# A change to a kernel

A Trainium2 kernel in raw Bass. Each change is traced through the code before it is run; then its result is given, and at the end why.

## The inputs

From the reference program:

~~~python
kernel_name = 'mk_gnn_preln_d4_gnn_r64_c1bc0d'
~~~

The reference program's inputs, by name, type and shape:

~~~text
x: float32 [100000, 128]
src: int32 [25000]
dst: int32 [25000]
edge_attr_128: float32 [25000, 128]
edge_type_9: int32 [25000]
L0_gnn_W_neigh1: float32 [128, 128]
L0_gnn_W_self1: float32 [128, 128]
L0_gnn_b_self1: float32 [128]
L0_gnn_W_neigh2: float32 [128, 128]
L0_gnn_W_self2: float32 [128, 128]
L0_gnn_b_self2: float32 [128]
L0_gnn_W_neigh3: float32 [128, 128]
L0_gnn_W_self3: float32 [128, 128]
L0_gnn_b_self3: float32 [128]
L1_gnn_W_O: float32 [128, 128]
L1_gnn_b_O: float32 [128]
L1_gnn_W_I: float32 [128, 128]
L1_gnn_b_I: float32 [128]
L1_gnn_W_S: float32 [128, 128]
L1_gnn_b_S: float32 [128]
L1_gnn_gamma: float32 [128]
L1_gnn_beta: float32 [128]
L2_gnn_W_msg: float32 [128, 128]
L2_gnn_b_msg: float32 [128]
L2_gnn_edge_embed: float32 [9, 128]
L2_gnn_W_ih: float32 [384, 128]
L2_gnn_W_hh: float32 [384, 128]
L2_gnn_b_ih: float32 [384]
L2_gnn_b_hh: float32 [384]
L3_gnn_W: float32 [128, 128]
L3_gnn_b: float32 [128]
~~~

## The kernel

This version passes the check below. Parts that the changes do not touch are left out, as marked.

~~~python
from contextlib import ExitStack
import concourse.bass as bass
# ... lines 3 to 8 stand in the diff
AX = mybir.AxisListType
D = 128
TILE = 4
ROWS = TILE * 128
EP = 125
EG = TILE * EP
LN_EPS = 1e-5
TYPES = 9
CHUNKS = 4
def sweep(eng, first, n, last, body, unroll=4, back=3, ahead=3, special=1):
    together(eng, [(first, n, last, special, body)], unroll, back, ahead)
def together(eng, parts, unroll=4, back=3, ahead=3):
# ... lines 21 to 23 left out
        for first, n, last, _, body in parts:
# ... lines 25 to 35 left out
def slot_value(g, s, slots=4):
    return (g - s) * (16 // slots) + 16
class Net:
    def __init__(self, nc, ctx, N, E):
        self.nc, self.ctx, self.N, self.E = nc, ctx, N, E
    def sb(self, name, shape, dt=F32):
        return self.ctx.enter_context(self.nc.sbuf_tensor(name, shape, dt))
    def sem(self, name):
        return self.ctx.enter_context(self.nc.semaphore(name))
# ... lines 45 to 47 left out
    def wait(self, eng, sem, value):
        if isinstance(value, int):
            eng.wait_ge(sem, value)
        else:
            self.hold(eng, sem, value)
    def sems(self, name, n):
        return [self.sem(f"{name}{k}") for k in range(n)]
# ... lines 55 to 70 left out
def load_weights(nc, m, a):
# ... lines 72 to 86 left out
    m.col = {name: m.COL[:, k:k + 1] for k, (name, _, _) in enumerate(cols)}
    for k, name in enumerate(["b_r", "b_z", "eps"]):
        m.col[name] = m.COL[:, 17 + k:18 + k]
    m.b3row = m.sb("b3row", [128, D])
    m.ident = m.sb("ident", [128, 128])
# ... lines 92 to 104 left out
    rest = [early.enter_context(nc.sbuf_tensor(f"embed_rest{k}", [TYPES, D], F32)) for k in range(3)]
# ... lines 106 to 108 left out
    s_t, s_c, s_b = m.sem("w_turned"), m.sem("w_copied"), m.sem("w_gate_bias")
# ... lines 110 to 163 left out
class Phase:
    def __init__(self, m, name):
        self.m, self.name, self.stack, self.used, self.padded = m, name, ExitStack(), [], []
    def sb(self, name, shape, dt=F32):
        return self.stack.enter_context(self.m.nc.sbuf_tensor(f"{self.name}_{name}", shape, dt))
    def slots(self, name, shape, dt=F32, count=4):
        return [self.sb(f"{name}_{k}", shape, dt) for k in range(count)]
    def sem(self, name):
        self.used.append(self.m.nc.alloc_semaphore(f"{self.name}_{name}"))
        return self.used[-1]
    def sems(self, name, count=4):
        return [self.sem(f"{name}_{k}") for k in range(count)]
# ... lines 176 to 181 left out
class Flow:
    def __init__(self, eng, has, m=None):
        self.eng, self.has, self.m = eng, has, m
    def wait(self, sem, value):
        if self.m is None or isinstance(value, int):
            self.eng.wait_ge(sem, value)
        else:
            self.m.hold(self.eng, sem, value)
    def after(self, sem, g):
        if self.has(g):
# ... lines 192 to 204 stand in the diff
    with nc.Block() as block:
        @block.vector
# ... lines 207 to 210 left out
def edge_rows(table, i):
    return table[bass.ds(i * ROWS, ROWS), :].rearrange("(c p) f -> p c f", p=128)
def attr_rows(m, i):
# ... lines 214 to 222 stand in the diff
        x_dram = a["x"]
        sb, groups = P.sb, -(-N // ROWS)
        last_chunk = first_group + n == groups
        x = [sb(f"x{k}", [128, TILE, D]) for k in range(8)]
        n1 = [sb(f"n1_{k}", [128, TILE, D]) for k in range(2)]
        n2 = [sb(f"n2_{k}", [128, TILE, D]) for k in range(2)]
        h0T = [sb(f"h0T{k}", [128, ROWS]) for k in range(2)]
# ... lines 230 to 236 stand in the diff
        rs = [sb(f"rs{k}", [128, 8]) for k in range(2)]
# ... lines 238 to 251 stand in the diff
            def body(i, u, has):
                if has(i + 5):
                    if has(i - 3):
                        sp.wait_ge(s_n1, i - 2)
                        sp.wait_ge(s_x1, i - 2)
# ... lines 257 to 284 stand in the diff
                    for j in range(TILE):
                        last = nc.vector.bn_stats(st[p][:, 4 + j, :], x[w][:, j, :])
                    last.then_inc(s_stx, 1)
                    m.wait(dve, s_stx, i + 3)
# ... lines 289 to 298 stand in the diff
                    dve.wait_ge(s_dv, 2 * (i + 2) + 2)
                if has(i + 1):
                    if has(i - 1):
                        dve.wait_ge(s_T1, i)
                    for j in range(TILE):
# ... lines 304 to 316 stand in the diff
            def setup():
                nc.vector.memset(mv[0][:], 1.0).then_inc(s_dv, 1)
                nc.vector.memset(mv[1][:], 1.0).then_inc(s_dv, 1)
                dve.wait_ge(s_dv, 2)
            setup()
            return START, n, LAST, 1, body
        def scalar(act):
            def evac(out, in_, func, ready, g, sem, **kw):
# ... lines 325 to 364 stand in the diff
            def body(i, u, has):
                p, q = u % 2, (u + 1) % 2
                if has(i):
                    pe.wait_ge(s_n1, i + 1)
                    if has(i - 1):
                        pe.wait_ge(s_h0, i)
# ... lines 371 to 376 stand in the diff
                        pe.wait_ge(s_x1, i - 1)
                    nc.tensor.matmul(pC[:], m.ones16[:], m.b3parts[:], start=True, stop=False, skip_group_check=True)
                    for j in range(TILE):
# ... lines 380 to 410 stand in the diff
           gpsimd_end=None):
# ... lines 412 to 422 stand in the diff
            if sync_once:
                sync_once(sp)
# ... lines 425 to 444 left out
def order_edges(nc, m, a):
    E = m.E
# ... lines 447 to 453 left out
    m.edge["ea"] = nc.dram_tensor("sorted_edge_attr", [E + 128 - EP, D], F32, kind="Internal").ap()
    m.ea_copied = 16 * (COPIES + 1)
    m.s_ea = m.nc.alloc_semaphore("edge_attr_copied")
    with Phase(m, "order") as P:
# ... lines 458 to 460 left out
        s_d, s_v, s_t, s_c = P.sem("keys"), P.sem("dve"), P.sem("pe"), P.sem("copied")
# ... lines 462 to 494 left out
        part, rank, rank_i = P.sb("rank_parts", [EP, 6]), P.sb("rank", [EP, T]), P.sb("rank_i", [EP, T], I32)
        idx = P.sb("idx", [EP, TILE], I32)
# ... lines 497 to 500 left out
        with nc.Block() as block:
# ... lines 502 to 516 left out
            def _(dve):
                with dve.If(unsorted > 0):
# ... lines 519 to 526 left out
                    with dve.Fori(0, T) as t:
                        tc = bass.ds(t, 1)
                        own = by_column[:, :, tc].rearrange("q p o -> q (p o)")
# ... lines 530 to 541 left out
            def _(pool):
                with pool.If(unsorted > 0):
# ... lines 544 to 548 left out
                    with pool.Fori(0, n) as i:
                        nc.gpsimd.memset(idx[:], 0).then_inc(s_w, 1)
                        m.hold(pool, s_w, i * 2 + 1)
                        nc.gpsimd.tensor_copy(idx[:], rank_i[:, bass.ds(i * TILE, TILE)]).then_inc(s_a, 1)
                        for k in tables:
                            nc.gpsimd.tensor_copy(word[k][:], cols[k][:, bass.ds(i * TILE, TILE)]).then_inc(s_a, 1)
                        m.hold(pool, s_a, i * 4 + 5)
                        m.hold(pool, s_e, i * 16 + 16)
                        for c in range(TILE):
                            to = bass.IndirectOffsetOnAxis(ap=idx[:, c:c + 1], axis=0)
                            for k, table in tables.items():
                                pool.indirect_dma_start(out=table, out_offset=to, in_=word[k][:, c:c + 1], in_offset=None).then_inc(s_o, 16)
                            pool.indirect_dma_start(out=m.edge["ea"], out_offset=to, in_=ea[:, c, :], in_offset=None).then_inc(s_o, 16)
                        m.hold(pool, s_o, i * 256 + 256)
                        nc.gpsimd.memset(idx[:], 0).then_inc(s_w, 1)
                        m.hold(pool, s_w, i * 2 + 2)
def edges_setup(nc, m, a):
    N, E = m.N, m.E
# ... lines 567 to 573 stand in the diff
    m.inv_d = m.sb("inverse_degree_dst", [128, T])
    m.inv_s = m.sb("inverse_degree_src", [128, T])
# ... lines 576 to 580 left out
    m.before = m.sb("before", [EP, TILE, EG])
# ... lines 582 to 590 left out
    m.VT = nc.dram_tensor("values", [T * 128, D], F32, kind="Internal").ap()
# ... lines 592 to 604 left out
    def sb(name, shape, dt=F32):
        return keep.enter_context(nc.sbuf_tensor("es_" + name, shape, dt))
# ... lines 607 to 619 left out
    ccorr, before = m.ccorr, m.before
# ... lines 621 to 623 left out
    posf, epos = sb("posf", [128, T]), sb("epos", [EP, T])
    tb = sb("tb", [EP, T])
    lo_i, hi_i = sb("lo_i", [EP, T], I32), sb("hi_i", [EP, T], I32)
    lo_f, hi_f = sb("lo_f", [EP, T]), sb("hi_f", [EP, T])
# ... lines 628 to 635 stand in the diff
    s_ld = m.sem("es_ld")
    s_p, s_v, s_t, s_st = m.sem("es_pool"), m.sem("es_dve"), m.sem("es_pe"), m.sem("es_out")
# ... lines 638 to 641 left out
    c_pos = [sb(f"c_pos{k}", [128, TILE]) for k in range(4)]
    with nc.Block() as block:
        @block.sync
        def _(sp):
# ... lines 646 to 654 left out
            for c in range(2):
                for k, table in ((0, m.KD), (1, m.KS), (2, m.KT)):
                    sp.dma_start(table[c * TC:(c + 1) * TC, :], rf[k][c][:]).then_inc(s_st, 16)
# ... lines 658 to 681 left out
        def _(dve):
# ... lines 683 to 754 left out
            nc.vector.scalar_tensor_tensor(t3[:], dlo_f[:], float(NH), dhi_f[:], ALU.mult, ALU.add).then_inc(s_v, 1)
# ... lines 756 to 758 left out
            nc.vector.tensor_scalar(i_position[0:EP], t2[:], 1.0, None, ALU.add).then_inc(s_v, 1)
        @block.tensor
        def _(pe):
# ... lines 762 to 768 left out
            for c in range(2):
                cs = slice(c * TC, (c + 1) * TC)
                for k, (mask, cnt) in enumerate(((m.M1, lcnt), (m.M2, hcnt))):
# ... lines 772 to 774 left out
            pe.wait_ge(s_v, 38)
            for k, rows in enumerate((rf[0], rf[1], notfirst, ccr, ish, ist)):
# ... lines 777 to 783 stand in the diff
        def _(dve):
            def body(i, u, has):
                f = Flow(dve, has)
                p = u % 2
# ... lines 788 to 796 stand in the diff
                nc.vector.tensor_scalar(hist[:, h, :], m.bank[h][:, 0:NH], 1.0, None, ALU.max).then_inc(s_c, 1)
            dve.wait_ge(s_c, 2)
            nc.vector.reciprocal(nodes[:, :, :, 0], hist[:]).then_inc(s_c, 1)
        @block.tensor
        def _(pe):
            def body(i, u, has):
# ... lines 803 to 805 left out
                for c in range(TILE):
                    first = isinstance(i, int) and i == 0 and c == 0
                    end = isinstance(i, int) and i == n - 1 and c == TILE - 1
                    for h in range(2):
                        last = nc.tensor.matmul(m.bank[h][:, 0:NH], oh_lo[p][:, c, h * 128:(h + 1) * 128], oh_hi[p][:, c, :],
                                                start=first, stop=end, skip_group_check=True)
                last.then_inc(s_hm, 1)
            sweep(pe, 0, n, n - 1, body, back=4, ahead=0, special=1)
    with Phase(m, "positions") as P:
        s_ext, s_pi, s_pg = P.sem("rows_125_126"), P.sem("idx"), P.sems("stored")
        def store_positions(pool):
            def body(i, u, has):
                if isinstance(i, int) and i == 0:
# ... lines 819 to 832 stand in the diff
            sp.dma_start(m.kext[EP:EP + 1, :], m.kext[0:1, :]).then_inc(s_ext, 16)
            sp.dma_start(m.kext[EP + 1:EP + 2, :], m.kext[EP - 1:EP, :]).then_inc(s_ext, 16)
        beside(nc, m, a, P, 0, gpsimd=store_positions, gpsimd_end=lambda pool: finish(pool, s_pg, n, 64), sync_once=fill,
               sync_end=lambda sp: sp.wait_ge(s_ext, 16 * 3))
    with Phase(m, "lookup") as P:
        s_i2, s_lk, s_cp, s_f = P.sem("idx"), P.sems("got"), P.sem("copied"), P.sem("table_rows")
        got = P.slots("row", [128, TILE, 2])
        def look_up(pool):
            def body(i, u, has):
                f = Flow(pool, has, m)
                f.after(s_cp, i - 4)
                gather(nc, pool, f, i_row, c_dst, s_i2, i, u, NODES, got, s_lk)
            return 0, n, n - 1, 0, body
        def copy(dve):
            def body(i, u, has):
                if has(i - 1):
                    v = (u - 1) % 4
                    f = Flow(dve, has)
                    f.landed(s_lk, i - 1, v, 64)
                    nc.vector.tensor_copy(tb[:, bass.ds((i - 1) * TILE, TILE)], got[v][0:EP, :, 1])
                    nc.vector.tensor_copy(m.inv_s[0:EP, bass.ds((i - 1) * TILE, TILE)], got[v][0:EP, :, 0]).then_inc(s_cp, 1)
# ... lines 854 to 861 left out
            nc.vector.tensor_tensor(m.i_tb[0:EP], total[:], epos[:], ALU.add).then_inc(s_f, 1)
# ... lines 863 to 873 stand in the diff
    if add:
        f.landed(landed, i - 1, u - 1, 64)
    for c in range(TILE):
        pool.indirect_dma_start(out=table, out_offset=bass.IndirectOffsetOnAxis(ap=idx[u][:, c:c + 1], axis=0),
                                in_=rows[u][:, c, :], in_offset=None, bounds_check=table.shape[0] - 1, oob_is_err=False,
# ... lines 879 to 883 left out
def first_last_sums(nc, m, V, i):
    for c in range(TILE):
        last = nc.tensor.matmul(m.bank[7][:, bass.ds((i * TILE + c) * 2, 2)], V[0:EP, c, :],
                                m.ind[0:EP, bass.ds(i * TILE + c, 1), :].rearrange("p a k -> p (a k)"),
                                start=True, stop=True, skip_group_check=True)
    return last
def share_segments(nc, m, name):
    TC, T = m.TC, m.T
    with Phase(m, name) as P:
        HL = P.sb("first_last", [128, 2, T])
        X = [[P.sb(f"rows{k}{c}", [TC, D]) for c in range(2)] for k in range(2)]
        R = [[P.sb(f"shared{k}{c}", [TC, D]) for c in range(2)] for k in range(2)]
        s_hl, s_t, s_x, s_m, s_r, s_out = (P.sem(k) for k in ("hl", "turned", "rows", "summed", "shared", "out"))
        with nc.Block() as block:
# ... lines 898 to 923 left out
            def _(sp):
                table = m.VT.rearrange("(t p) f -> t p f", p=128)
# ... lines 926 to 931 left out
    def __init__(self, nc, m, P, tiles, name="ln"):
        self.nc, self.m, self.tiles = nc, m, tiles
        self.st = P.slots(name + "_st", [128, tiles, 6])
        self.mv = P.slots(name + "_mv", [128, tiles, 2])
        self.sd = P.slots(name + "_sd", [128, tiles])
        self.rs = P.slots(name + "_rs", [128, tiles])
        self.nb = P.slots(name + "_nb", [128, tiles])
        self.s_st, self.s_mv, self.s_sd, self.s_rs, self.s_nb = (P.sem(f"{name}_{k}") for k in ("st", "mv", "sd", "rs", "nb"))
    def stats(self, dve, f, i, v, rows, np_=EP):
# ... lines 941 to 959 left out
    def relu(self, out, rows, v, first=0, np_=EP):
# ... lines 961 to 973 left out
        a1T, a2T = P.slots("a1T", [128, EG]), P.slots("a2T", [128, EG])
# ... lines 975 to 979 left out
        s_kr, s_sr, s_c, s_fin, s_ext = P.sems("krow"), P.sems("srow"), P.sem("counts"), P.sem("finish"), P.sem("ext")
        s_is, s_id, s_gs, s_gd = P.sem("idx_s"), P.sem("idx_d"), P.sems("got_src"), P.sems("got_dst")
        s_xo, s_vo, s_ho, s_1o, s_2o = (P.sems(k) for k in ("xd_out", "v_out", "hd_out", "a1_out", "a2_out"))
        s_h, s_T, s_hsT, s_hdT, s_hl = (P.sem(k) for k in ("h", "T", "hsT", "hdT", "firstlast"))
        s_m1, s_a1T, s_m2, s_a2T, s_b1, s_a1, s_b2, s_a2 = (P.sem(k) for k in ("m1", "a1T", "m2", "a2T", "b1", "a1", "b2", "a2"))
        bS, bD, b1, b2, r1, r2 = m.bank[0:6]
# ... lines 986 to 989 left out
                def body(i, u, has):
                    f = Flow(pool, has, m)
                    f.after(s_h, i - 4)
                    f.landed(s_xo, i - 4, u)
                    gather(nc, pool, f, m.i_src, idx_s, s_is, i, u, a["x"], xs_whole, s_gs)
                    gather(nc, pool, f, m.i_dst, idx_d, s_id, i, u, a["x"], xd_whole, s_gd)
# ... lines 996 to 1151 left out
def selectors(nc, m, f, i, u, krow, S, s_k, s_sel, s_agg, mean=True):
# ... lines 1153 to 1167 left out
        last = nc.tensor.matmul(bank[:, cs], V[u][0:EP + 2, c, :], S[u][:, cs], start=True, stop=True)
    last.then_inc(s_agg, 1)
def layer(nc, m, k, H_in, H_out, table):
    n = m.T // TILE
    with Phase(m, f"B{k}") as P:
        V, krow, S = P.slots("V", [128, TILE, D]), P.slots("krow", [128, EG]), P.slots("S", [EP + 2, EG])
        h, agg, o = P.slots("h", [128, EG]), P.slots("agg", [128, EG]), P.slots("o", [128, EG])
        rows_whole, rows = edge_slots(P, "rows")
        s_V, s_k, s_h, s_oo, s_ro = (P.sems(x) for x in ("V", "k", "h", "o_out", "rows_out"))
        s_sel, s_agg, s_ac, s_m, s_o, s_T, s_r = (P.sem(x) for x in ("sel", "agg", "aggcopy", "m", "o", "T", "r"))
        clear_pads(nc, P)
        with nc.Block() as block:
# ... lines 1180 to 1200 left out
                def body(i, u, has):
                    f = Flow(dve, has)
                    if has(i + 1):
                        selectors(nc, m, f, i + 1, (u + 1) % 4, krow, S, s_k, s_sel, s_agg)
                    if has(i - 2):
                        v = (u - 2) % 4
                        f.after(s_T, i - 2)
                        f.landed(s_ro, i - 6, v)
                        nc.vector.tensor_copy(rows[v][:], m.bank[4 + v % 2][0:EP, :].rearrange("p (c f) -> p c f", c=TILE)).then_inc(s_r, 1)
# ... lines 1210 to 1226 left out
            def _(pe):
                def body(i, u, has):
# ... lines 1229 to 1239 left out
                    if has(i - 2):
# ... lines 1241 to 1243 left out
                        for c in range(TILE):
                            last = nc.tensor.transpose(m.bank[4 + v % 2][0:EP, c * D:(c + 1) * D], o[v][:, c * EP:(c + 1) * EP], m.ident[:])
                        last.then_inc(s_T, 1)
                sweep(pe, 0, n, n + 1, body, back=4, ahead=0, special=0)
def take(nc, m, a, k, table, chunk):
# ... lines 1249 to 1268 stand in the diff
        def tensor(pe):
            def body(i, u, has):
# ... lines 1271 to 1277 stand in the diff
def third_layer(nc, m, a):
    n = m.T // TILE
    with Phase(m, "B3") as P:
        V, krow, S = P.slots("V", [128, TILE, D]), P.slots("krow", [128, EG]), P.slots("S", [EP + 2, EG])
# ... lines 1282 to 1285 left out
        idx = P.slots("idx", [128, TILE], I32)
        ln = Norm(nc, m, P, TILE)
        s_V, s_k, s_h, s_x, s_ho, s_To, s_sc = (P.sems(x) for x in ("V", "k", "h", "x", "h1_out", "h1T_out", "x1_out"))
        s_sel, s_agg, s_ac, s_m, s_xb, s_x1, s_h1, s_T, s_hT, s_i = \
            (P.sem(x) for x in ("sel", "agg", "aggcopy", "m", "xb", "x1", "h1", "T", "h1T", "idx"))
        clear_pads(nc, P)
        with nc.Block() as block:
            @block.sync
            def _(sp):
                def load(f, i, u):
                    sum_loads(sp, m, f, i, u, V, krow, s_V, s_k, s_sel, s_agg)
                    f.after(s_m, i - 4)
                    sp.dma_start(h[u][:], turned(m.HDa, i)).then_inc(s_h[u], 16)
# ... lines 1299 to 1316 left out
                def body(i, u, has):
                    if has(i - 3):
                        f = Flow(pool, has, m)
                        f.after(s_x1, i - 3)
                        f.landed(s_sc, i - 7, u + 1, 64)
                        scatter(nc, pool, f, m.i_dst2f, idx, s_i, i - 3, (u - 3) % 4, m.XH, x1_whole, s_sc)
# ... lines 1323 to 1397 left out
        idx, h = P.slots("idx", [128, TILE], I32), P.slots("h", [EP, TILE, D])
        x_whole, x = gathered(P, "x")
        V_whole, V, ea_whole, ea = edge_slots(P, "V", "ea")
        ln = Norm(nc, m, P, TILE)
        s_i, s_h, s_v, s_hl = (P.sem(k) for k in ("idx", "h", "v", "firstlast"))
        s_g, s_e, s_vo = (P.sems(k) for k in ("got", "ea", "v_out"))
# ... lines 1404 to 1407 left out
                def body(i, u, has):
                    f = Flow(pool, has, m)
                    f.after(s_h, i - 4)
                    gather(nc, pool, f, m.i_src2, idx, s_i, i, u, m.XH, x_whole, s_g)
# ... lines 1412 to 1417 left out
                def body(i, u, has):
                    f = Flow(sp, has)
                    if has(i + 3):
                        load(f, i + 3, (u + 3) % 4)
                    if has(i - 3):
                        v = (u - 3) % 4
                        f.after(s_v, i - 3)
                        sp.dma_start(value_tiles(m, i - 3), V_whole[v][:]).then_inc(s_vo[v], 16)
# ... lines 1426 to 1447 left out
                def body(i, u, has):
                    f = Flow(act, has)
                    if has(i):
                        ln.root(f, i, u)
                    if has(i - 1):
                        v = (u - 1) % 4
                        f.after(ln.s_nb, i - 1)
                        f.after(s_v, i - 5)
                        ln.relu(h[v], [x[v][:, c, :] for c in range(TILE)], v).then_inc(s_h, 1)
# ... lines 1457 to 1459 left out
                def body(i, u, has):
                    f = Flow(pe, has)
                    f.after(s_v, i)
                    first_last_sums(nc, m, V[u], i).then_inc(s_hl, 1)
# ... lines 1464 to 1468 left out
        V, krow, S = P.slots("V", [128, TILE, D]), P.slots("krow", [128, EG]), P.slots("S", [EP + 2, EG])
        h, agg = P.slots("h", [128, EG]), P.slots("agg", [128, EG])
        g_whole, g = edge_slots(P, "g")
        idx = P.slots("idx", [128, TILE], I32)
        s_V, s_k, s_h, s_sc = (P.sems(x) for x in ("V", "k", "h", "g_out"))
        s_sel, s_agg, s_ac, s_m, s_g, s_i = (P.sem(x) for x in ("sel", "agg", "aggcopy", "m", "g", "idx"))
# ... lines 1475 to 1478 left out
                def body(i, u, has):
                    f = Flow(sp, has)
                    sum_loads(sp, m, f, i, u, V, krow, s_V, s_k, s_sel, s_agg)
                    f.after(s_m, i - 4)
                    sp.dma_start(h[u][:], turned(m.HDb, i)).then_inc(s_h[u], 16)
# ... lines 1484 to 1486 left out
                def body(i, u, has):
                    f = Flow(pool, has, m)
                    f.after(s_g, i)
                    f.landed(s_sc, i - 4, u, 64)
                    scatter(nc, pool, f, m.i_dst2f1, idx, s_i, i, u, m.XH, g_whole, s_sc)
# ... lines 1492 to 1495 left out
                def body(i, u, has):
                    f = Flow(dve, has)
                    if has(i - 1):
                        v = (u - 1) % 4
                        f.after(s_agg, i - 1)
                        f.after(s_m, i - 5)
                        nc.vector.tensor_copy(agg[v][:], m.bank[v % 2][:, 0:EG]).then_inc(s_ac, 1)
                    if has(i + 1):
                        selectors(nc, m, f, i + 1, (u + 1) % 4, krow, S, s_k, s_sel, s_agg)
# ... lines 1505 to 1507 left out
                def body(i, u, has):
                    f = Flow(act, has)
                    f.after(s_m, i)
                    f.landed(s_sc, i - 4, u, 64)
                    nc.scalar.activation(g[u][:], m.bank[2 + u % 2][0:EP, :].rearrange("p (c f) -> p c f", c=TILE), ACT.Copy,
                                         scale=1.0 / 3.0).then_inc(s_g, 1)
# ... lines 1514 to 1528 left out
                            nc.tensor.matmul(o, h[v][:, cs], m.w["S"], start=True, stop=False)
# ... lines 1530 to 1532 left out
def add_to_src(nc, m, name, load, table, index, weight=None):
# ... lines 1534 to 1541 left out
        idx = P.slots("idx", [128, TILE], I32)
        s_l, s_e, s_k, s_sc = (P.sems(x) for x in ("r", "ea", "k", "out"))
        s_v, s_eq, s_m, s_sT, s_w, s_o, s_i = (P.sem(x) for x in ("val", "eq", "m", "sumT", "w", "o", "idx"))
# ... lines 1545 to 1620 left out
                def body(i, u, has):
                    f = Flow(pool, has, m)
                    f.after(s_o, i)
                    f.landed(s_sc, i - 4, u, 64)
                    scatter(nc, pool, f, index, idx, s_i, i, u, table, out_whole, s_sc, add=True)
# ... lines 1626 to 1628 left out
    N = m.N
    n = -(-N // ROWS)
    with Phase(m, "BN") as P:
        g, st = P.slots("g", [128, TILE, D]), P.sb("stats", [128, n * 6])
# ... lines 1633 to 1641 left out
                def body(i, u, has):
                    f = Flow(sp, has)
                    f.after(s_T, i - 4)
                    rows, q = rows_of(i)
                    sp.dma_start(g[u][0:q], rows).then_inc(s_in[u], 16)
# ... lines 1647 to 1649 left out
                def body(i, u, has):
                    f = Flow(pe, has)
                    f.landed(s_in, i, u)
                    f.after(s_s, i - 4)
                    q = rows_of(i)[1]
                    for j in range(TILE):
                        last = nc.tensor.transpose(m.bank[u][:, j * q:(j + 1) * q], g[u][0:q, j, :], m.ident[0:q, 0:q])
                    last.then_inc(s_T, 1)
# ... lines 1658 to 1665 left out
                def body(i, u, has):
                    f = Flow(dve, has)
                    f.after(s_T, i)
                    nc.vector.bn_stats(st[:, bass.ds(i * 6, 6)], m.bank[u][:, 0:TILE * rows_of(i)[1]]).then_inc(s_s, 1)
# ... lines 1670 to 1694 left out
        idx = P.slots("idx", [128, TILE], I32)
        x_whole, x = gathered(P, "x", width=2 * D)
        t, t2, x2, h = (P.slots(k, [EP, TILE, D]) for k in ("t", "t2", "x2", "h"))
        V_whole, V = edge_slots(P, "V")
        hT, trow, one = P.slots("hT", [128, EG]), P.slots("types", [3 * TYPES, EG]), P.slots("onehot", [3 * TYPES, EG], BF16)
        ln = Norm(nc, m, P, TILE)
        s_i, s_t, s_x2, s_h, s_T, s_hT, s_m, s_one, s_v, s_hl = \
            (P.sem(k) for k in ("idx", "t", "x2", "h", "T", "hT", "m", "onehot", "v", "firstlast"))
        s_g, s_ty, s_vo = (P.sems(k) for k in ("got", "types", "v_out"))
        rows = lambda r: r[0:EP, :].unsqueeze(1).to_broadcast([EP, TILE, D])
# ... lines 1705 to 1708 left out
                def body(i, u, has):
                    f = Flow(pool, has, m)
                    f.after(s_x2, i - 4)
                    gather(nc, pool, f, m.i_src, idx, s_i, i, u, m.XG, x_whole, s_g)
# ... lines 1713 to 1719 left out
                def body(i, u, has):
                    f = Flow(sp, has)
                    if has(i + 3):
                        load(f, i + 3, (u + 3) % 4)
                    if has(i - 4):
                        f.after(s_v, i - 4)
                        sp.dma_start(value_tiles(m, i - 4), V_whole[u][:]).then_inc(s_vo[u], 16)
# ... lines 1727 to 1797 left out
    N = m.N
# ... lines 1799 to 1809 left out
        hT, r, z, rn, nT, dT, q, hn = (P.slots(k, [128, W], count=4 if k in ("hT", "z", "n") else 2)
                                       for k in ("hT", "r", "z", "rn", "n", "d", "q", "hnew"))
        st, mv, ve = P.slots("st", [np_, TILE, 6]), P.slots("mv", [np_, TILE, 2]), P.slots("ve", [np_, TILE])
        rs, nb = P.slots("rs", [np_, TILE]), P.slots("nb", [np_, TILE])
# ... lines 1814 to 1825 left out
            s_V, s_k = P.sems("V"), P.sems("k")
            s_sel, s_agg, s_ac, s_i = (P.sem(k) for k in ("sel", "agg", "aggcopy", "idx"))
        rows = lambda w: w[0:np_, :].unsqueeze(1).to_broadcast([np_, TILE, D])
        def base_of(g):
            return min(g * ROWS, N - ROWS) if isinstance(g, int) else g * ROWS
        special = 0 if sparse else 1
        per = 64 if sparse else 16
# ... lines 1833 to 1867 left out
                        nc.gpsimd.tensor_tensor(rs[v][:], ve[v][:], m.minus_half[0:np_, :], ALU.pow).then_inc(s["rs"], 1)
# ... lines 1869 to 1933 left out
                        nc.vector.scalar_tensor_tensor(nb[v][:], mv[v][:, :, 0], -1.0, rs[v][:], ALU.mult, ALU.mult).then_inc(s["nb"], 1)
# ... lines 1935 to 2021 left out
        idx, h = P.slots("idx", [128, TILE], I32), P.slots("h", [EP, TILE, D])
        x_whole, x, L_whole, L = edge_slots(P, "x", "L")
        hT = P.slots("hT", [128, EG])
        ln = Norm(nc, m, P, TILE)
        s_i, s_h, s_T, s_hT, s_m, s_l = (P.sem(k) for k in ("idx", "h", "T", "hT", "m", "l"))
# ... lines 2027 to 2031 left out
                def body(i, u, has):
                    f = Flow(pool, has, m)
                    f.landed(s_x, i, u)
                    scatter(nc, pool, f, m.i_dstf, idx, s_i, i, u, m.out, x_whole, s_sc)
# ... lines 2036 to 2043 left out
                def body(i, u, has):
                    f = Flow(sp, has)
                    if has(i + 3):
                        load(f, i + 3, (u + 3) % 4)
                    if has(i - 4):
                        f.after(s_l, i - 4)
                        sp.dma_start(edge_rows(m.LT, i - 4), L_whole[u][:]).then_inc(s_lo[u], 16)
# ... lines 2051 to 2109 left out
        m.XG = nc.dram_tensor("node_table", [m.N, 2 * D], F32, kind="Internal").ap()
# ... lines 2111 to 2129 left out
def kernel(**inputs):
# ... lines 2131 to 2139 left out
    N, E = arrays["x"].shape[0], arrays["src"].shape[0]
# ... lines 2141 to 2145 left out
~~~

## The check

Each version is built for the chip and then run in the instruction-level simulator with its race detector on. The run must end, and the outputs must be finite and agree with the reference within bounds. A version can fail by a data race, a semaphore race, a deadlock, NaN or inf, wrong values, a read of memory that it has not written, or a refusal by the build. The simulator fills memory that was never written with NaN and refuses most reads of bytes that still belong to an earlier tile.

## Change 1, to the kernel above

~~~diff
--- before.py
+++ after.py
@@ -3,6 +3,7 @@
 from concourse import mybir
 F32 = mybir.dt.float32
 BF16 = mybir.dt.bfloat16
+F16 = mybir.dt.float16
 I32 = mybir.dt.int32
 ALU = mybir.AluOpType
 ACT = mybir.ActivationFunctionType
@@ -192,13 +193,14 @@
             self.wait(sem, g + 1)
     def landed(self, sems, g, v, per=16):
         if self.has(g):
-            self.wait(sems[v % 4], (g - v % 4) * (per // 4) + per)
+            q = len(sems)
+            self.wait(sems[v % q], (g - v % q) * (per // q) + per)
 def edge_slots(P, *names):
     whole = [P.slots(name, [128, TILE, D]) for name in names]
     P.padded += [t for w in whole for t in w]
     return [x for w in whole for x in (w, [t[0:EP] for t in w])]
-def gathered(P, *names, width=D):
-    whole = [P.slots(name, [128, TILE, width]) for name in names]
+def gathered(P, *names, width=D, count=4):
+    whole = [P.slots(name, [128, TILE, width], count=count) for name in names]
     return [x for w in whole for x in (w, [t[0:EP] for t in w])]
 def clear_pads(nc, P):
     s_pad = P.sem("pads")
@@ -214,9 +216,8 @@
     rows = m.edge["ea"][bass.ds(i * EG, EG), :]
     return bass.AP(rows.tensor, rows.offset, [[D, 128], [EP * D, TILE], [1, D]])
 def finish(eng, sems, n, per=16):
-    for v in range(4):
-        if len(range(v, n, 4)):
-            eng.wait_ge(sems[v], per * len(range(v, n, 4)))
+    for v, sem in enumerate(sems):
+        eng.wait_ge(sem, per * len(range(v, n, len(sems))))
 class DenseFirst:
     def __init__(self, nc, m, a, P, first_group, n):
         N = m.N
@@ -230,7 +231,7 @@
         a1T = [sb(f"a1T{k}", [128, ROWS]) for k in range(2)]
         a2T = [sb(f"a2T{k}", [128, ROWS]) for k in range(2)]
         hT = [sb(f"hT{k}", [128, ROWS]) for k in range(2)]
-        xg = [sb(f"xg{k}", [128, TILE, 2 * D]) for k in range(4)]
+        xg = [sb(f"xg{k}", [128, TILE, 2 * D]) for k in range(8)]
         st = [sb(f"st{k}", [128, 8, 6]) for k in range(2)]
         mv = [sb(f"mv{k}", [128, 8, 2]) for k in range(2)]
         sd = [sb(f"sd{k}", [128, 8]) for k in range(2)]
@@ -238,14 +239,13 @@
         nb = [sb(f"nb{k}", [128, 8]) for k in range(2)]
         pT1, pA, pB, pC, pG, pT2 = m.bank[0:6]
         s_x = P.sems("d1_x_in", 8)
-        s_st = P.sems("d1_xg_out")
+        s_st = P.sems("d1_xg_out", 8)
         s_n1, s_n2 = P.sem("d1_n1"), P.sem("d1_n2")
         s_T1, s_A, s_B, s_C, s_G, s_T2 = (P.sem("d1_" + k) for k in ("T1", "A", "B", "C", "G", "T2"))
         s_h0, s_a1, s_a2, s_h, s_g = (P.sem("d1_" + k) for k in ("h0T", "a1T", "a2T", "hT", "g"))
         s_x1, s_sd, s_dv = P.sem("d1_x1"), P.sem("d1_sd"), P.sem("d1_dve")
         s_stx, s_mvx, s_st1, s_mv1 = P.sem("d1_stats_x"), P.sem("d1_mean_var_x"), P.sem("d1_stats_x1"), P.sem("d1_mean_var_x1")
-        FIRST, LAST = -5, n + 2
-        START = -2
+        FIRST, START, LAST = -5, -2, n + 4
         def base_of(g):
             return min((first_group + g) * ROWS, N - ROWS) if isinstance(g, int) else (first_group + g) * ROWS
         def sync(sp):
@@ -257,28 +257,20 @@
                     v = (u + 5) % 8
                     sp.dma_start(x[v][:], x_dram[bass.ds(base_of(i + 5), ROWS), :].rearrange("(p j) f -> p j f", j=TILE))\
                       .then_inc(s_x[v], 16)
-                if has(i - 3):
-                    v = (u - 3) % 4
-                    sp.wait_ge(s_g, i - 2)
-                    sp.wait_ge(s_x1, i - 2)
+                if has(i - 5):
+                    sp.wait_ge(s_g, i - 4)
+                    sp.wait_ge(s_x1, i - 4)
                     lo = 0
-                    if last_chunk and isinstance(i, int) and i - 3 == n - 1:
+                    if last_chunk and isinstance(i, int) and i - 5 == n - 1:
                         lo = ((groups - 1) * ROWS - (N - ROWS)) // TILE
-                    sp.dma_start(m.XG[bass.ds(base_of(i - 3) + lo * TILE, ROWS - lo * TILE), :].rearrange("(p j) f -> p j f", j=TILE),
-                                 xg[v][lo:128, :, :]).then_inc(s_st[v], 16)
+                    sp.dma_start(m.XG[bass.ds(base_of(i - 5) + lo * TILE, ROWS - lo * TILE), :].rearrange("(p j) f -> p j f", j=TILE),
+                                 xg[(u - 5) % 8][lo:128, :, :]).then_inc(s_st[(u - 5) % 8], 16)
             return FIRST, n, LAST, 1, body
         def stored(sp):
             finish(sp, s_st, n)
         def vector(dve):
             def body(i, u, has):
                 p, q = u % 2, (u + 1) % 2
-                if has(i - 1):
-                    v = (u - 1) % 4
-                    dve.wait_ge(s_C, i)
-                    if has(i - 5):
-                        dve.wait_ge(s_st[v], slot_value(i - 5, v))
-                    nc.vector.tensor_tensor(xg[v][:, :, 0:D], pC[:].rearrange("p (j f) -> p j f", j=TILE), x[(u - 1) % 8][:], ALU.add)\
-                      .then_inc(s_x1, 1)
                 if has(i + 2):
                     w = (u + 2) % 8
                     dve.wait_ge(s_x[w], slot_value(i + 2, w, 8))
@@ -289,10 +281,17 @@
                     for j in range(TILE):
                         last = nc.vector.bn_aggr(mv[p][:, 4 + j, :], st[p][:, 4 + j, :])
                     last.then_inc(s_mvx, 1)
-                if has(i + 1) or has(i - 2):
+                if has(i - 2):
+                    v = (u - 2) % 8
+                    dve.wait_ge(s_C, i - 1)
+                    if has(i - 10):
+                        dve.wait_ge(s_st[v], slot_value(i - 10, v, 8))
+                    nc.vector.tensor_tensor(xg[v][:, :, 0:D], pC[:].rearrange("p (j f) -> p j f", j=TILE), x[v][:], ALU.add)\
+                      .then_inc(s_x1, 1)
+                if has(i + 1) or has(i - 3):
                     dve.wait_ge(s_sd, i + 2)
-                    if has(i - 4):
-                        dve.wait_ge(s_n2, i - 3)
+                    if has(i - 5):
+                        dve.wait_ge(s_n2, i - 4)
                     nc.vector.reciprocal(rs[q][:], sd[q][:]).then_inc(s_dv, 1)
                     dve.wait_ge(s_dv, 2 * (i + 2) + 1)
                     nc.vector.scalar_tensor_tensor(nb[q][:], mv[q][:, :, 0], -1.0, rs[q][:], ALU.mult, ALU.mult).then_inc(s_dv, 1)
@@ -304,13 +303,12 @@
                         last = nc.vector.tensor_scalar(n1[q][:, j, :], x[(u + 1) % 8][:, j, :], rs[q][:, 4 + j:5 + j],
                                                        nb[q][:, 4 + j:5 + j], ALU.mult, ALU.add)
                     last.then_inc(s_n1, 1)
-                if has(i - 1):
-                    v = (u - 1) % 4
-                    dve.wait_ge(s_x1, i)
+                if has(i - 2):
+                    dve.wait_ge(s_x1, i - 1)
                     for j in range(TILE):
-                        last = nc.vector.bn_stats(st[p][:, j, :], xg[v][:, j, 0:D])
+                        last = nc.vector.bn_stats(st[p][:, j, :], xg[(u - 2) % 8][:, j, 0:D])
                     last.then_inc(s_st1, 1)
-                    m.wait(dve, s_st1, i)
+                    m.wait(dve, s_st1, i - 1)
                     for j in range(TILE):
                         last = nc.vector.bn_aggr(mv[p][:, j, :], st[p][:, j, :])
                     last.then_inc(s_mv1, 1)
@@ -325,40 +323,39 @@
                 act.wait_ge(ready, g + 1)
                 nc.scalar.activation(out, in_, func, **kw).then_inc(sem, 1)
             def body(i, u, has):
-                p = u % 2
+                p, q = u % 2, (u + 1) % 2
                 if has(i):
                     if has(i - 2):
                         act.wait_ge(s_A, i - 1)
                     evac(h0T[p][:], pT1[:], ACT.Relu, s_T1, i, s_h0)
+                if has(i - 4):
+                    if has(i - 6):
+                        act.wait_ge(s_G, i - 5)
+                    evac(hT[p][:], pT2[:], ACT.Copy, s_T2, i - 4, s_h)
+                if has(i - 1):
+                    if has(i - 3):
+                        act.wait_ge(s_C, i - 2)
+                    evac(a2T[q][:], pB[:], ACT.Relu, s_B, i - 1, s_a2, bias=m.col["b2"])
+                if has(i - 3):
+                    if has(i - 5):
+                        act.wait_ge(s_T2, i - 4)
+                    act.wait_ge(s_dv, 2 * (i + 2) + 2)
+                    for j in range(TILE):
+                        last = nc.scalar.activation(n2[q][:, j, :], xg[(u - 3) % 8][:, j, 0:D], ACT.Relu, scale=rs[q][:, j:j + 1],
+                                                    bias=nb[q][:, j:j + 1])
+                    last.then_inc(s_n2, 1)
+                if has(i):
                     if has(i - 2):
                         act.wait_ge(s_B, i - 1)
                     evac(a1T[p][:], pA[:], ACT.Relu, s_A, i, s_a1, bias=m.col["b1"])
-                if has(i - 2):
-                    if has(i - 4):
-                        act.wait_ge(s_T2, i - 3)
-                    act.wait_ge(s_dv, 2 * (i + 2) + 2)
-                    q = (u + 1) % 2
-                    for j in range(TILE):
-                        last = nc.scalar.activation(n2[p][:, j, :], xg[(u - 2) % 4][:, j, 0:D], ACT.Relu, scale=rs[q][:, j:j + 1],
-                                                    bias=nb[q][:, j:j + 1])
-                    last.then_inc(s_n2, 1)
-                if has(i - 3):
-                    act.wait_ge(s_x1, i - 2)
-                    evac(xg[(u - 3) % 4][:, :, D:2 * D], pG[:].rearrange("p (j f) -> p j f", j=TILE), ACT.Copy,
-                         s_G, i - 3, s_g, scale=1.0 / 3.0)
-                if has(i):
-                    if has(i - 2):
-                        act.wait_ge(s_C, i - 1)
-                    evac(a2T[p][:], pB[:], ACT.Relu, s_B, i, s_a2, bias=m.col["b2"])
-                if has(i - 2):
-                    if has(i - 4):
-                        act.wait_ge(s_G, i - 3)
-                    evac(hT[p][:], pT2[:], ACT.Copy, s_T2, i - 2, s_h)
-                if has(i - 1) or has(i + 2):
+                if has(i - 5):
+                    evac(xg[(u - 5) % 8][:, :, D:2 * D], pG[:].rearrange("p (j f) -> p j f", j=TILE), ACT.Copy,
+                         s_G, i - 5, s_g, scale=1.0 / 3.0)
+                if has(i - 2) or has(i + 2):
                     if has(i + 2):
                         act.wait_ge(s_mvx, i + 3)
-                    if has(i - 1):
-                        act.wait_ge(s_mv1, i)
+                    if has(i - 2):
+                        act.wait_ge(s_mv1, i - 1)
                     nc.scalar.activation(sd[p][:], mv[p][:, :, 1], ACT.Sqrt, bias=m.col["eps"]).then_inc(s_sd, 1)
             return START, n, LAST, 1, body
         def tensor(pe):
@@ -371,6 +368,31 @@
                     for j in range(TILE):
                         last = nc.tensor.transpose(pT1[:, j * 128:(j + 1) * 128], n1[p][:, j, :], m.ident[:])
                     last.then_inc(s_T1, 1)
+                if has(i - 4):
+                    pe.wait_ge(s_n2, i - 3)
+                    if has(i - 5):
+                        pe.wait_ge(s_h, i - 4)
+                    for j in range(TILE):
+                        last = nc.tensor.transpose(pT2[:, j * 128:(j + 1) * 128], n2[p][:, j, :], m.ident[:])
+                    last.then_inc(s_T2, 1)
+                if has(i - 1):
+                    pe.wait_ge(s_a1, i)
+                    if has(i - 2):
+                        pe.wait_ge(s_a2, i - 1)
+                    nc.tensor.matmul(pB[:], m.w["self2"], a1T[q][:], start=True, stop=True).then_inc(s_B, 1)
+                if has(i):
+                    pe.wait_ge(s_h0, i + 1)
+                    if has(i - 1):
+                        pe.wait_ge(s_a1, i)
+                    nc.tensor.matmul(pA[:], m.w["self1"], h0T[p][:], start=True, stop=True).then_inc(s_A, 1)
+                if has(i - 5):
+                    pe.wait_ge(s_h, i - 4)
+                    if has(i - 6):
+                        pe.wait_ge(s_g, i - 5)
+                    for j in range(TILE):
+                        last = nc.tensor.matmul(pG[:, j * D:(j + 1) * D], hT[q][:, j * 128:(j + 1) * 128], m.w["S"],
+                                                start=True, stop=True)
+                    last.then_inc(s_G, 1)
                 if has(i - 1):
                     pe.wait_ge(s_a2, i)
                     if has(i - 2):
@@ -380,31 +402,6 @@
                         last = nc.tensor.matmul(pC[:, j * D:(j + 1) * D], a2T[q][:, j * 128:(j + 1) * 128], m.w["self3"],
                                                 start=False, stop=True, skip_group_check=True)
                     last.then_inc(s_C, 1)
-                if has(i):
-                    pe.wait_ge(s_h0, i + 1)
-                    if has(i - 1):
-                        pe.wait_ge(s_a1, i)
-                    nc.tensor.matmul(pA[:], m.w["self1"], h0T[p][:], start=True, stop=True).then_inc(s_A, 1)
-                if has(i - 3):
-                    pe.wait_ge(s_h, i - 2)
-                    if has(i - 4):
-                        pe.wait_ge(s_g, i - 3)
-                    for j in range(TILE):
-                        last = nc.tensor.matmul(pG[:, j * D:(j + 1) * D], hT[q][:, j * 128:(j + 1) * 128], m.w["S"],
-                                                start=True, stop=True)
-                    last.then_inc(s_G, 1)
-                if has(i):
-                    pe.wait_ge(s_a1, i + 1)
-                    if has(i - 1):
-                        pe.wait_ge(s_a2, i)
-                    nc.tensor.matmul(pB[:], m.w["self2"], a1T[p][:], start=True, stop=True).then_inc(s_B, 1)
-                if has(i - 2):
-                    pe.wait_ge(s_n2, i - 1)
-                    if has(i - 3):
-                        pe.wait_ge(s_h, i - 2)
-                    for j in range(TILE):
-                        last = nc.tensor.transpose(pT2[:, j * 128:(j + 1) * 128], n2[p][:, j, :], m.ident[:])
-                    last.then_inc(s_T2, 1)
             return START, n, LAST, 1, body
         self.sync, self.vector, self.scalar, self.tensor, self.stored = sync, vector, scalar, tensor, stored
 def beside(nc, m, a, P, chunk, sync=None, vector=None, gpsimd=None, tensor=None, sync_once=None, sync_end=None, vector_end=None,
@@ -412,11 +409,8 @@
     groups = -(-m.N // ROWS)
     first = chunk * groups // CHUNKS
     dense = DenseFirst(nc, m, a, P, first, (chunk + 1) * groups // CHUNKS - first)
-    def in_fours(part):
-        first, n, last, special, body = part
-        return first, n, last, special, lambda i, u, has: body(i, u % 4, has)
     def sweeps(eng, own, other):
-        together(eng, ([own(eng)] if own else []) + ([in_fours(other(eng))] if other else []), unroll=8, back=7, ahead=5)
+        together(eng, ([own(eng)] if own else []) + ([other(eng)] if other else []), unroll=8, back=10, ahead=5)
     with nc.Block() as block:
         @block.sync
         def _(sp):
@@ -567,7 +561,7 @@
     T = E // EP
     TC = T // 2
     LOW = 256
-    NH = -(-N // LOW)
+    NH = -(-N // (2 * LOW)) * 2
     BIG = float(1 << 22)
     m.T, m.TC = T, TC
     m.kext = m.sb("dst_keys", [128, T])
@@ -628,8 +622,9 @@
     i_row, i_position = sb("i_row", [128, T], I32), sb("i_position", [128, T], I32)
     dhi_i, dlo_i, dhi_f, dlo_f = sb("dhi_i", [EP, T], I32), sb("dlo_i", [EP, T], I32), sb("dhi_f", [EP, T]), sb("dlo_f", [EP, T])
     io_lo, io_hi = sb("io_lo", [128, LOW]), sb("io_hi", [128, NH])
-    oh_lo = [sb(f"oh_lo{k}", [EP, TILE, LOW], BF16) for k in range(2)]
-    oh_hi = [sb(f"oh_hi{k}", [EP, TILE, NH], BF16) for k in range(2)]
+    io_lo16, io_hi16 = sb("io_lo16", [128, LOW], F16), sb("io_hi16", [128, NH], F16)
+    oh_lo = [sb(f"oh_lo{k}", [EP, TILE, LOW], F16) for k in range(2)]
+    oh_hi = [sb(f"oh_hi{k}", [EP, TILE, NH], F16) for k in range(2)]
     hist = sb("hist", [128, 2, NH])
     nodes = sb("nodes", [128, 2, NH, 2])
     n = T // TILE
@@ -777,7 +772,7 @@
                 for c in range(2):
                     last = nc.tensor.transpose(m.bank[k][0:EP, c * TC:(c + 1) * TC], rows[c][:], m.ident[0:TC, 0:TC])
             last.then_inc(s_t, 1)
-    s_oh, s_hm, s_c = m.sem("es_onehot"), m.sem("es_hist"), m.sem("es_chain")
+    s_oh, s_hm, s_c, s_16 = m.sem("es_onehot"), m.sem("es_hist"), m.sem("es_chain"), m.sem("es_iota16")
     c_dst = [sb(f"i_pos{k}", [128, TILE], I32) for k in range(4)]
     with nc.Block() as block:
         @block.vector
@@ -788,9 +783,12 @@
                 f.after(s_hm, i - 2)
                 for c in range(TILE):
                     t = bass.ds(i * TILE + c, 1)
-                    nc.vector.tensor_scalar(oh_lo[p][:, c, :], io_lo[0:EP, :], lo_f[:, t], None, ALU.is_equal)
-                    last = nc.vector.tensor_scalar(oh_hi[p][:, c, :], io_hi[0:EP, :], hi_f[:, t], None, ALU.is_equal)
+                    nc.vector.tensor_scalar(oh_lo[p][:, c, :], io_lo16[0:EP, :], lo_f[:, t], None, ALU.is_equal)
+                    last = nc.vector.tensor_scalar(oh_hi[p][:, c, :], io_hi16[0:EP, :], hi_f[:, t], None, ALU.is_equal)
                 last.then_inc(s_oh, 1)
+            nc.vector.tensor_copy(io_lo16[:], io_lo[:]).then_inc(s_16, 1)
+            nc.vector.tensor_copy(io_hi16[:], io_hi[:]).then_inc(s_16, 1)
+            dve.wait_ge(s_16, 2)
             sweep(dve, 0, n, n - 1, body, back=4, ahead=0, special=0)
             dve.wait_ge(s_hm, n)
             for h in range(2):
@@ -819,14 +817,15 @@
                     pool.wait_ge(s_ext, 16 * 3)
                 f = Flow(pool, has, m)
                 f.landed(s_pg, i - 4, u, 64)
-                nc.gpsimd.tensor_copy(c_dst[u][:], i_position[:, bass.ds(i * TILE, TILE)]).then_inc(s_pi, 1)
-                nc.gpsimd.tensor_copy(c_pos[u][:], posf[:, bass.ds(i * TILE, TILE)]).then_inc(s_pi, 1)
+                v = u % 4
+                nc.gpsimd.tensor_copy(c_dst[v][:], i_position[:, bass.ds(i * TILE, TILE)]).then_inc(s_pi, 1)
+                nc.gpsimd.tensor_copy(c_pos[v][:], posf[:, bass.ds(i * TILE, TILE)]).then_inc(s_pi, 1)
                 f.wait(s_pi, i * 2 + 2)
                 for c in range(TILE):
                     pool.indirect_dma_start(out=NODES.rearrange("n (k o) -> (n k) o", o=1),
-                                            out_offset=bass.IndirectOffsetOnAxis(ap=c_dst[u][:, c:c + 1], axis=0),
-                                            in_=c_pos[u][:, c:c + 1], in_offset=None, bounds_check=2 * LOW * NH - 1, oob_is_err=False)\
-                        .then_inc(s_pg[u], 16)
+                                            out_offset=bass.IndirectOffsetOnAxis(ap=c_dst[v][:, c:c + 1], axis=0),
+                                            in_=c_pos[v][:, c:c + 1], in_offset=None, bounds_check=2 * LOW * NH - 1, oob_is_err=False)\
+                        .then_inc(s_pg[v], 16)
             return 0, n, n - 1, 0, body
         def fill(sp):
             sp.dma_start(NODES.rearrange("(h p a) k -> p h (a k)", h=2, p=128), nodes[:].rearrange("p h a k -> p h (a k)")).then_inc(s_ext, 16)
@@ -863,11 +862,11 @@
         beside(nc, m, a, P, 1, vector=copy, vector_end=table_rows, gpsimd=look_up)
     keep.close()
 def gather(nc, pool, f, index, idx, s_idx, i, u, table, rows, landed):
-    nc.gpsimd.tensor_copy(idx[u][:], index[:, bass.ds(i * TILE, TILE)]).then_inc(s_idx, 1)
+    nc.gpsimd.tensor_copy(idx[u % 4][:], index[:, bass.ds(i * TILE, TILE)]).then_inc(s_idx, 1)
     f.after(s_idx, i)
     for c in range(TILE):
-        pool.indirect_dma_start(out=rows[u][:, c, :], out_offset=None, in_=table,
-                                in_offset=bass.IndirectOffsetOnAxis(ap=idx[u][:, c:c + 1], axis=0)).then_inc(landed[u], 16)
+        pool.indirect_dma_start(out=rows[u % len(rows)][:, c, :], out_offset=None, in_=table,
+                                in_offset=bass.IndirectOffsetOnAxis(ap=idx[u % 4][:, c:c + 1], axis=0)).then_inc(landed[u % 4], 16)
 def scatter(nc, pool, f, index, idx, s_idx, i, u, table, rows, landed, add=False):
     nc.gpsimd.tensor_copy(idx[u][:], index[:, bass.ds(i * TILE, TILE)]).then_inc(s_idx, 1)
     f.after(s_idx, i)
@@ -1249,20 +1248,20 @@
     n = m.T // TILE
     with Phase(m, f"G{k}") as P:
         idx = P.slots("idx", [128, TILE], I32)
-        V_whole, V = gathered(P, "V")
-        s_i, s_g, s_vo, s_hl = P.sem("idx"), P.sems("got"), P.sems("v_out"), P.sem("firstlast")
+        V_whole, V = gathered(P, "V", count=8)
+        s_i, s_g, s_vo, s_hl = P.sem("idx"), P.sems("got"), P.sems("v_out", 8), P.sem("firstlast")
         def gpsimd(pool):
             def body(i, u, has):
                 f = Flow(pool, has, m)
-                f.landed(s_vo, i - 4, u)
-                f.after(s_hl, i - 4)
+                f.landed(s_vo, i - 8, u)
+                f.after(s_hl, i - 8)
                 gather(nc, pool, f, m.i_tb, idx, s_i, i, u, table, V_whole, s_g)
             return 0, n, n - 1, 0, body
         def sync(sp):
             def body(i, u, has):
                 if has(i - 1):
                     f = Flow(sp, has)
-                    v = (u - 1) % 4
+                    v = (u - 1) % 8
                     f.landed(s_g, i - 1, v, 64)
                     sp.dma_start(value_tiles(m, i - 1), V_whole[v][:]).then_inc(s_vo[v], 16)
             return 1, n, n, 0, body
@@ -1271,7 +1270,7 @@
                 if has(i - 1):
                     f = Flow(pe, has)
                     f.landed(s_g, i - 1, u - 1, 64)
-                    first_last_sums(nc, m, V[(u - 1) % 4], i - 1).then_inc(s_hl, 1)
+                    first_last_sums(nc, m, V[(u - 1) % 8], i - 1).then_inc(s_hl, 1)
             return 1, n, n, 0, body
         beside(nc, m, a, P, chunk, sync=sync, gpsimd=gpsimd, tensor=tensor, sync_end=lambda sp: finish(sp, s_vo, n))
     share_segments(nc, m, f"G{k}_shared")
~~~

### Trace

1. Hunks in order.
 - The `F16` name is added.
 - `landed` and `finish` take the slot count from `len(sems)`; `gathered` gains `count`.
 - `DenseFirst`: `xg` and `s_st` go from 4 to 8, `LAST` becomes n + 4, and later stages move by one or two trips on all engines. It uses banks 0 to 5.
 - `beside` drops `in_fours`, so the other sweep sees `u` in 0..7, and `back` becomes 10.
 - `NH` is made even; the histogram one-hots become fp16, with `io_lo16`, `io_hi16` and `s_16`.
 - `store_positions` and `gather` reduce `u` modulo 4.
 - `take`: `V` and `s_vo` go to 8, the throttle moves to i - 8; `idx` and `s_g` stay at 4.

2. `landed` arithmetic. With 8 semaphores and per 16, group 0 waits for 0 * 2 + 16 = 16 and group 8 for 8 * 2 + 16 = 32. With 4 and per 64, group 4 in slot 0 waits for 4 * 16 + 64 = 128. `finish` waits for 16 times the uses of each semaphore, and for 0 on an unused one, which is already met. The arithmetic holds.

3. Dense x1 and `xg`. Vector trip i writes `xg[(u - 2) % 8]`, group i - 2, after `dve.wait_ge(s_C, i - 1)`. The slot's former group is i - 10, and `slot_value(i - 10, v, 8)` at i = 10 is 16, its first store. The store of group i - 5 waits for `s_g` and `s_x1` at i - 4, which counts group i - 5 in both. The last trip n + 4 stores group n - 1.

4. Does removing `act.wait_ge(s_x1, i - 2)` before the `pG` copy open a race on `xg`? The copy writes columns D:2D of group i - 5. Two trips earlier the same engine waited on `s_dv` for n2 of that group. That value follows `s_sd`, `s_mv1` and the x1 write, which itself waited for the old store. The chain closes it.

5. Dense statistics. Act trip i gives `s_sd` count i + 3; vector trip i waits for i + 2, so act trip i - 1. That act trip wants `s_mv1` at i - 2, group i - 3, made in vector trip i - 1. `rs[q]` is rewritten after `s_n2` reaches i - 4, which is group i - 5, the reader of the former trip of that parity. At i = -1 the `s_dv` waits are 3 and 4 after the setup's 2, so counts agree. A chunk short enough to leave a gap between `has(i + 2)` and `has(i - 2)` would disturb this.

6. PE and act order, middle trip i. PE: T1 of i, T2 of i - 4, B of i - 1, A of i, G of i - 5, C of i - 1. Act: h0 of i, hT of i - 4, a2 of i - 1, n2 of i - 3, a1 of i, `pG` copy of i - 5, sd. B needs a1 of i - 1 from act's last trip; A needs h0, act's first; C needs a2 of i - 1 and x1 of i - 2, which needs C of i - 2 from PE's last trip. Each wait points to an earlier item, so no cycle appears. Overwrites check too: `a1T[p]` waits for B of i - 2, `a2T[q]` for C of i - 3, `hT[p]` for G of i - 6, `n2[q]` for T2 of i - 5. Each bank's next matmul waits for its evacuation.

7. Histogram. `io_lo16` holds 0..255, exact in fp16, and `dve.wait_ge(s_16, 2)` orders the copies before the reads. Ones and zeros in fp16 multiply exactly into fp32 PSUM. The scalars are the same fp32 pointers. An even `NH` enlarges the bins, and the `NODES` bounds use `NH`. Legal and exact.

8. `store_positions` and `look_up`. Position stores keep the i - 4 `landed` wait with `u % 4` slots. `look_up` keeps `f.after(s_cp, i - 4)`, whose copy waited for `s_lk` of i - 4, so gather i - 4 has landed before slot reuse. With `rows[u % len(rows)]` and `landed[u % 4]`, both stay correct for `u` up to 7.

9. `take`, first trips. Gather 0 puts four DMAs on `s_g[0]`, 64 in all. Trips 4 to 7 have no i - 8, so neither `f.landed(s_vo, i - 8, u)` nor `f.after(s_hl, i - 8)` waits. Gather 4 then rewrites `idx[0]`, waits only for its own copy in `f.after(s_idx, i)`, and issues four DMAs that also use `landed[u % 4]`, thus `s_g[0]`. Their destination is `V_whole[4]`, so data slots do not clash.

10. Can the wait for gather 0 be met by gather 4's increments? SP and PE wait for `s_g[0]` at 64, as `f.landed(s_g, i - 1, v, 64)` with g = 0. Neither gather 4 nor any wait on pool requires gather 0 to have landed. The Trainium skill's DMA page says that a DMA's semaphore is raised by up to 16 engines that finish independently, and that with two DMAs in flight on one semaphore a wait can pass before the first has fully landed. So 60 from gather 0 plus 4 from gather 4 meet 64 with rows of `V_whole[0]` still missing. Before the change, `f.landed(s_vo, i - 4, u)` made gather i wait for the store of i - 4, which had waited for gather i - 4 in full; that line is gone.

11. A middle trip. Gather 12 waits for store and sums of group 4; gather 8, also on `s_g[0]`, may still be in flight. Its wait is 8 * 16 + 64 = 192, which gather 12's increments can help meet. The overlap recurs throughout. The final `finish(sp, s_vo, n)` does not help earlier waits.

12. `idx`. Pool copies index 4 into `idx[0]` while gather 0 may not have finished. Software descriptors are made by Q7 cores from the index; if that read belongs to the DMA, this is a data race too. If it belongs to Pool's issue, the overlap is mostly ordered. The printed lines do not settle which.

13. Space grows by 16 KiB per partition for `xg` in each dense phase and 8 KiB for `V`; the total cannot be formed.

14. Weighing. The dense pipeline, histogram and first two phases close. `take` leaves eight gathers in flight over four completion semaphores, on every schedule with no ordering line, so a semaphore race is forecast. The `idx` overwrite as a data race is second. A pass would require gathers on one Pool queue to be treated as completing in order, which the skill denies.

Verdict before the run: it fails with a semaphore race (chance of passing: 30 in 100).

### Result

The version failed with a data race.

~~~text
RaceCondition: Single-core race (core 0)
WRITE(G1_idx_0) without proper synchronization with prior op READ(G1_idx_0) that updates G1_got_0 to 16, but this WRITE only waited on G1_got_0 >= 0 since its last clear or decrement (1194 increments before that are not counted).
Prior Instruction I-16447 :  PL DMACopy out=[dt.float32@G1_V_0_set:[[512, 128], [1, 128]]] in=[dt.float32@layer1_rows_set:[[128, 51200], [1, 128]], dt.int32@G1_idx_0_set:[[4, 128], [1, 1]], R[Pool_last_index_16445]] queue=qPoolDynamic mode=Copy oob_is_err=True cce_op=AluOpType.bypass single_packet=False ant_dge_precooked=False  update:S[G1_got_0]+=16
Current Instruction I-16499 :  PL TensorCopy out=[dt.int32@G1_idx_0_set:[[4, 128], [1, 4]]] in=[dt.int32@i_tb_set+16:[[200, 128], [1, 4]]]  update:S[G1_idx]++1
~~~

## Trying a fix

Step 12 names this fault: the copy for trip 4 (`i_tb_set+16`) rewrites `G1_idx_0` while gather 0's DMA, raising `G1_got_0` to 16, may still read it. Steps 9 and 10 show the shared `s_g`. Eight `idx` slots and eight `s_g` semaphores match the i - 8 waits.

~~~diff
--- before.py
+++ after.py
@@ -863,9 +863,10 @@
     keep.close()
 def gather(nc, pool, f, index, idx, s_idx, i, u, table, rows, landed):
-    nc.gpsimd.tensor_copy(idx[u % 4][:], index[:, bass.ds(i * TILE, TILE)]).then_inc(s_idx, 1)
+    nc.gpsimd.tensor_copy(idx[u % len(idx)][:], index[:, bass.ds(i * TILE, TILE)]).then_inc(s_idx, 1)
     f.after(s_idx, i)
     for c in range(TILE):
         pool.indirect_dma_start(out=rows[u % len(rows)][:, c, :], out_offset=None, in_=table,
-                                in_offset=bass.IndirectOffsetOnAxis(ap=idx[u % 4][:, c:c + 1], axis=0)).then_inc(landed[u % 4], 16)
+                                in_offset=bass.IndirectOffsetOnAxis(ap=idx[u % len(idx)][:, c:c + 1], axis=0))\
+            .then_inc(landed[u % len(landed)], 16)
 def scatter(nc, pool, f, index, idx, s_idx, i, u, table, rows, landed, add=False):
     nc.gpsimd.tensor_copy(idx[u][:], index[:, bass.ds(i * TILE, TILE)]).then_inc(s_idx, 1)
@@ -1248,7 +1249,7 @@
     n = m.T // TILE
     with Phase(m, f"G{k}") as P:
-        idx = P.slots("idx", [128, TILE], I32)
+        idx = P.slots("idx", [128, TILE], I32, count=8)
         V_whole, V = gathered(P, "V", count=8)
-        s_i, s_g, s_vo, s_hl = P.sem("idx"), P.sems("got"), P.sems("v_out", 8), P.sem("firstlast")
+        s_i, s_g, s_vo, s_hl = P.sem("idx"), P.sems("got", 8), P.sems("v_out", 8), P.sem("firstlast")
         def gpsimd(pool):
             def body(i, u, has):
~~~

Gather i now reuses `idx`, `V` and `s_g` only after the store of i - 8, which followed the full landing of gather i - 8. With eight semaphores `landed` gives 64 for group 0 and 128 for group 8, so counts agree. The other gathers keep four of each. The cost is 64 bytes of index data per partition and four semaphores, whose total is not printed. A later phase or the last dense chunk could still hide a fault; a pass is more likely. Chance of passing: 84 in 100.

The patched version passed the check.

The pass confirms that reuse distance 8 for `idx` and `s_g` agrees with the i - 8 waits; the patched version was not run on a chip. It cures the fault and gives up only 64 bytes of index data per partition and four semaphores. No run tested the index slots and the semaphores apart. Another place to mend is `gpsimd` in `take`: `f.landed(s_g, i - 4, u, 64)` would let four slots of each serve, with at most four gathers outstanding (not run).

## Why change 1 failed

The deciding rule comes from the message: with no explicit Pool drain between, Pool queue order alone does not end an indirect DMA's index read; a wait for its completion semaphore does. The passing kernel's `f.landed(s_vo, i - 4, u)` protected the slot, because that store had waited for gather i - 4's 64.

Whether the index overwrite harms a chip is unclear: by the DMA page of the Trainium skill, Q7 cores generate the descriptors, and `f.after(s_idx, i)` waits on later Pool copies lie between. The shared `s_g` would be harmful by that page (not run).

The trace in hindsight. Step 12 reached the right lines, then left them with "The printed lines do not settle which". It allowed that the index read might end at Pool's issue. The operand `ap=idx[u % 4][:, c:c + 1]` belongs to the `indirect_dma_start`, whose only completion mark is `.then_inc(landed[u % 4], 16)`, and Pool waits on nothing that follows it before trip 8. The old i - 4 throttle, which step 10 quoted for the semaphore, was equally the guard of `idx`.

Step 14 ranked wrongly as well. Trip 4's copy is issued before any of gather 4's DMAs, so the overwrite precedes every increment that the semaphore race needs.

The shared-semaphore fault of steps 10 and 11 stands: gather 4's increments are ordered neither after the wait for 64 nor after gather 0's increments. The failing run stopped before reporting it. In the patched version gather 8, the next to use `s_g[0]`, waits through the store for gather 0's full 64.

To carry over. When a change deepens a gather's data slots and moves its throttle back, check every other buffer and semaphore that the old wait protected, the index tile first: with no explicit Pool drain between, Pool queue order alone does not end an indirect DMA's index read; waiting for the DMA's full completion count does, by the engine that rewrites the index or through a wait that is ordered after such a wait, as the store's was here.
